# A change to a kernel

A Trainium2 kernel in raw Bass. Each change is traced through the code before it is run; then its result is given, and at the end why.

## The inputs

From the reference program:

~~~python
kernel_name = 'mk_perceiver_d2_seqx_r8_4d8f72'
~~~

The reference program's inputs, by name, type and shape:

~~~text
x: float32 [32, 64, 128]
ctx_1024: float32 [32, 128, 128]
mask_Bx1xSxS2_ik1: int32 [32, 1, 64, 128]
L0_xattn_WQ: float32 [128, 1024]
L0_xattn_WK: float32 [128, 1024]
L0_xattn_WV: float32 [128, 1024]
L0_xattn_WO: float32 [1024, 128]
L0_xattn_bO: float32 [128]
L0_attn_scale1: float32 [128]
L0_attn_scale2: float32 [128]
L0_attn_gamma: float32 [128]
L0_attn_qkv_w: float32 [384, 128]
L0_attn_proj_w: float32 [128, 128]
L0_attn_proj_b: float32 [128]
L0_attn_conv1_w: float32 [256, 128]
L0_attn_conv1_b: float32 [256]
L0_attn_conv2_w: float32 [128, 256]
L0_attn_conv2_b: float32 [128]
L0_ffn_router_w: float32 [128, 4]
L0_ffn_router_b: float32 [4]
L0_ffn_wq: float32 [4, 128, 128]
L0_ffn_bq: float32 [4, 128]
L0_ffn_wk: float32 [4, 128, 128]
L0_ffn_bk: float32 [4, 128]
L0_ffn_wv: float32 [4, 128, 128]
L0_ffn_bv: float32 [4, 128]
L0_ffn_wo: float32 [4, 128, 128]
L0_ffn_bo: float32 [4, 128]
L1_xattn_W_out: float32 [128, 128]
L1_xattn_b_out: float32 [128]
L1_attn_Wq: float32 [128, 128]
L1_attn_bq: float32 [128]
L1_attn_Wk: float32 [128, 128]
L1_attn_bk: float32 [128]
L1_attn_Wv: float32 [128, 128]
L1_attn_bv: float32 [128]
L1_attn_Wo: float32 [128, 128]
L1_attn_bo: float32 [128]
L1_attn_rel_emb: float32 [511, 8]
L1_ffn_ln1_weight: float32 [128]
L1_ffn_ln1_bias: float32 [128]
L1_ffn_ln2_weight: float32 [128]
L1_ffn_ln2_bias: float32 [128]
L1_ffn_qkv_weight: float32 [256, 128]
L1_ffn_proj_weight: float32 [128, 128]
L1_ffn_router_weight: float32 [128, 8]
L1_ffn_moe_w1: float32 [8, 128, 512]
L1_ffn_moe_w2: float32 [8, 512, 128]
~~~

## The kernel

This version passes the check below. Parts that the changes do not touch are left out, as marked.

~~~python
from contextlib import ExitStack
import concourse.bass as bass
from concourse import mybir
from concourse.alu_op_type import AluOpType as ALU
ACT = mybir.ActivationFunctionType
AX = mybir.AxisListType
F32 = mybir.dt.float32
BF16 = mybir.dt.bfloat16
I32 = mybir.dt.int32
U32 = mybir.dt.uint32
B, S, D = 32, 64, 128
KEYS = 128
# ... lines 13 to 15 left out
P = 128
TILES = B * S // P
# ... lines 18 to 23 left out
E1, TOPK, FFN = 8, 2, 512
# ... lines 25 to 28 left out
PACK = [("ident", 128), ("WQT", 1024), ("WKT", 1024), ("WVT", 1024), ("WO", 1024),
# ... lines 30 to 74 left out
def wait(eng, sem, value):
# ... lines 76 to 78 left out
    else:
        assert value.min_val > 0, "a wait in a loop has to be on a count above zero"
    eng.wait_ge(sem, value)
class Chain:
    def __init__(self, sem):
        self.sem, self.n = sem, 0
    def link(self, eng, ins):
        ins.then_inc(self.sem, 1)
        self.n += 1
        eng.wait_ge(self.sem, self.n)
def bc(ap, shape):
    return ap.broadcast_to(shape)
def build(nc, A, out):
    es = ExitStack()
    with es:
        def sb(name, shape, dt=F32):
            return es.enter_context(nc.sbuf_tensor(name, shape, dt))
        held = []
        def sems(st, prefix, names):
            got = {x: nc.alloc_semaphore(prefix + x) for x in names.split()}
            held.extend(got.values())
            return got
        def clear_semaphores():
            nc.clear_and_free_semaphores(held)
            nc.all_engine_barrier()
            held.clear()
        W = sb("W", [P, WCOLS])
        R = sb("R", [P, RCOLS])
        X = sb("X", [P, TILES, D])
        XnT = sb("XnT", [D, TILES * P])
        nhalf = sb("nhalf", [P, TILES])
        early = es.enter_context(ExitStack())
        ctx = early.enter_context(nc.sbuf_tensor("ctx", [KEYS, B, D], F32))
        ctxT = early.enter_context(nc.sbuf_tensor("ctxT", [D, B, KEYS], F32))
        def w(name, lo=0, n=None):
            o, width = OFF[name]
            return W[:, o + lo:o + (lo + n if n is not None else width)]
        def row(name, lo=0, n=None):
            o, width = ROFF[name]
            return R[:, o + lo:o + (lo + n if n is not None else width)]
        ident = w("ident")
        psS = [es.enter_context(nc.psum_tensor(f"scores{i}", [P, UCOL], F32)) for i in range(2)]
        psT = es.enter_context(nc.psum_tensor("probsT", [P, UCOL], F32))
        psO = es.enter_context(nc.psum_tensor("mixed", [P, 512], F32))
        psM = es.enter_context(nc.psum_tensor("misc", [P, 512], F32))
        def dram(name, shape, dt=F32):
            return nc.dram_tensor(name, shape, dt, kind="Internal").ap()
        shared = dict(nc=nc, A=A, out=out, es=es, early=early, sb=sb, sems=sems, W=W, R=R, X=X, XnT=XnT, ctx=ctx, ctxT=ctxT, nhalf=nhalf, w=w, row=row,
                     ident=ident, psS=psS, psT=psT, psO=psO, psM=psM, dram=dram)
        K = type("K", (), shared)
        load(K)
        stages = [stage_cross_wide, stage_linear, stage_mlp, stage_expert_attention, stage_cross_masked,
                  stage_relative, stage_causal, stage_moe]
        for f in stages:
            f(K)
            if f is stage_cross_masked:
                early.close()
            if f in (stage_mlp, stage_relative):
                clear_semaphores()
def load(K):
    nc = K.nc
    K.load = K.sems(K.es, "load_", "x weights first rest const")
    s = K.load
    with nc.Block() as block:
        @block.sync
        def _(sp):
            sp.dma_start(K.X[:, :, :], K.A["x"].rearrange("t p d -> p t d")).then_inc(s["x"], 16)
            sp.dma_start(K.W[:, 0:P], K.A["wpack"][:, 0:P]).then_inc(s["x"], 16)
            sp.dma_start(K.W[:, P:EARLY], K.A["wpack"][:, P:EARLY]).then_inc(s["weights"], 16)
            sp.dma_start(K.ctxT[:, :, :], K.A["ctxT"].rearrange("b d k -> d b k")).then_inc(s["first"], 16)
            sp.dma_start(K.ctx[:, :, :], K.A["ctx"].rearrange("b k d -> k b d")).then_inc(s["first"], 16)
            sp.dma_start(K.R[:, :], K.A["rpack"].partition_broadcast(P)).then_inc(s["first"], 16)
            sp.dma_start(K.W[:, EARLY:], K.A["wpack"][:, EARLY:]).then_inc(s["rest"], 16)
            sp.wait_ge(s["x"], 32)
        @block.gpsimd
        def _(pool):
            pool.memset(K.nhalf[:, :], -0.5).then_inc(s["const"], 1)
            pool.wait_ge(s["const"], 1)
def norm_stats(dve, stats, st6, mv, src, groups, var_ready):
    for t in range(TILES):
        last = dve.bn_stats(st6[:, t, :], src[:, t, :])
    last.then_inc(stats, 1)
    dve.wait_ge(stats, 1)
    for t in range(TILES):
# ... lines 163 to 168 stand in the diff
    groups = TILES // G
    src = K.X if src is None else src
    with ExitStack() as st:
        s = K.sems(st, tag, "stats scaled var vareps rstd normed turned copied logits logitsout xT")
        sb = lambda n, sh: st.enter_context(nc.sbuf_tensor(tag + n, sh, F32))
        st6, mv, rstd = sb("st6", [P, TILES, 6]), sb("mv", [P, TILES, 2]), sb("rstd", [P, TILES])
        xn = sb("xn", [P, TILES, D]) if keep is None else keep
        xT = sb("xT", [P, 2, G * P])
        with nc.Block() as block:
            @block.vector
            def _(dve):
                def logits(g):
                    dve.wait_ge(s["logits"], g + 1)
                    dve.tensor_copy(router[2][:, g * G:(g + 1) * G, :],
                                    K.psO[:, 0:G * router[1]].rearrange("p (g e) -> p g e", g=G)).then_inc(s["logitsout"], 1)
                norm_stats(dve, s["stats"], st6, mv, src, groups, s["var"])
                for g in range(groups):
                    dve.wait_ge(s["rstd"], g + 1)
                    for t in range(g * G, (g + 1) * G):
                        last = dve.tensor_scalar(xn[:, t, :], src[:, t, :], mv[:, t, 0:1], rstd[:, t:t + 1],
                                                 ALU.subtract, ALU.mult)
                    if affine is not None:
                        rows = xn[:, g * G:(g + 1) * G, :]
                        for i, (op, v) in enumerate(((ALU.mult, affine[0]), (ALU.add, affine[1]))):
                            last.then_inc(s["scaled"], 1)
                            dve.wait_ge(s["scaled"], 2 * g + i + 1)
                            last = dve.tensor_tensor(rows, rows, bc(K.row(v).unsqueeze(1), [P, G, D]), op)
                    last.then_inc(s["normed"], 1)
                    if router is not None and g:
                        logits(g - 1)
                if router is not None:
# ... lines 200 to 205 stand in the diff
                    for i in range(G):
                        last = pe.transpose(K.psS[g % 2][:, i * P:(i + 1) * P], xn[:, g * G + i, :], K.ident)
                    last.then_inc(s["turned"], 1)
                    if router is not None:
                        pe.wait_ge(s["xT"], g + 1)
                        wait(pe, s["logitsout"], g)
                        for i in range(G):
# ... lines 213 to 218 stand in the diff
                    act.wait_ge(s["turned"], g + 1)
                    if router is not None:
                        wait(act, s["logits"], g - 1)
                        act.copy(xT[:, g % 2, :], K.psS[g % 2][:, 0:G * P]).then_inc(s["xT"], 1)
                    act.copy(K.XnT[:, g * G * P:(g + 1) * G * P], K.psS[g % 2][:, 0:G * P]).then_inc(s["copied"], 1)
            @block.gpsimd
            def _(pool):
                for g in range(groups):
                    tiles = slice(g * G, (g + 1) * G)
                    pool.wait_ge(s["var"], g + 1)
                    pool.tensor_scalar(rstd[:, tiles], mv[:, tiles, 1], LN_EPS, None, ALU.add).then_inc(s["vareps"], 1)
                    pool.wait_ge(s["vareps"], g + 1)
                    pool.tensor_tensor(rstd[:, tiles], rstd[:, tiles], K.nhalf[:, tiles], ALU.pow).then_inc(s["rstd"], 1)
UNIT_SEMS = "scored maxed shifted exped turned tcopied mixed recip normed "
class Attention:
    def __init__(self, K, st, s, tag, total, keys, scale, cols=UCOL):
        self.K, self.s, self.total, self.keys, self.scale, self.cols = K, s, total, keys, scale, cols
        self.groups = cols // keys
        nc = K.nc
        self.P = st.enter_context(nc.sbuf_tensor(tag + "P", [P, 2, cols], F32))
        self.PT = st.enter_context(nc.sbuf_tensor(tag + "PT", [P, 2, cols], F32))
        self.mx = st.enter_context(nc.sbuf_tensor(tag + "mx", [P, 2, self.groups], F32))
        self.banks = (cols + 511) // 512
    def scores_free(self, pe, a):
        wait(pe, self.s["shifted" if self.bias is None else "biased"], a.n - 1)
    def shift(self, dve, a):
        if not a.inside(self.total):
            return
        s, g = self.s, self.groups
        sc = self.K.psS[a.up][:, 0:self.cols].rearrange("p (g k) -> p g k", g=g)
        pr = self.P[:, a.up, :].rearrange("p (g k) -> p g k", g=g)
        mx = self.mx[:, a.up, :]
        top = bc(mx.unsqueeze(2), [P, g, self.keys])
        dve.wait_ge(s["scored"], a.n + 1)
        if self.bias is not None:
            wait(dve, s["turned"], (a.n - 1) * self.banks)
            self.bias(dve, a, pr, sc).then_inc(s["biased"], 1)
            dve.wait_ge(s["biased"], a.n + 1)
            sc = pr
        wait(dve, s["shifted"], a.n - 1)
        dve.tensor_reduce(mx, sc, AX.X, ALU.max).then_inc(s["maxed"], 1)
        if self.bias is None:
            wait(dve, s["turned"], (a.n - 1) * self.banks)
        dve.wait_ge(s["maxed"], a.n + 1)
        dve.tensor_tensor(pr, sc, top, ALU.subtract).then_inc(s["shifted"], 1)
    def exp(self, act, a):
        if not a.inside(self.total):
            return
        act.wait_ge(self.s["shifted"], a.n + 1)
        act.activation(self.P[:, a.up, :], self.P[:, a.up, :], ACT.Exp, scale=self.scale).then_inc(self.s["exped"], 1)
    def turn(self, pe, a):
        if not a.inside(self.total):
            return
        pe.wait_ge(self.s["exped"], a.n + 1)
        for b in range(self.banks):
            wait(pe, self.s["tcopied"], (a.n - 1) * self.banks + b + 1)
            for c in range(4):
                i = 4 * b + c
                last = pe.transpose(self.K.psT[:, i * P:(i + 1) * P], self.P[:, a.up, i * P:(i + 1) * P], self.K.ident)
            last.then_inc(self.s["turned"], 1)
    def tcopy(self, act, a):
        if not a.inside(self.total):
            return
        for b in range(self.banks):
            act.wait_ge(self.s["turned"], a.n * self.banks + b + 1)
            wait(act, self.s[self.reader[0]], (a.n - 1) * self.reader[1])
            act.copy(self.PT[:, a.up, b * 512:(b + 1) * 512], self.K.psT[:, b * 512:(b + 1) * 512]).then_inc(
                self.s["tcopied"], 1)
    bias = None
    reader = "mixed", 1
def stage_cross_wide(K):
    layer_norm(K, "n1_")
    nc, w = K.nc, K.w
    with ExitStack() as st:
        s = K.sems(st, "c1_", UNIT_SEMS + "chain cin pre preout gt gtout read rtout scaled y yout xin")
        sb = lambda n, sh, dt=F32: st.enter_context(nc.sbuf_tensor("c1_" + n, sh, dt))
        AQ = sb("AQ", [P, HEADS, D])
        VO = sb("VO", [P, HEADS, D])
        xs = sb("xs", [P, 2, P])
        GT = sb("GT", [P, 2, TB, HEADS, S])
# ... lines 299 to 304 left out
        M = K.psM
        at.reader = "read", 2
        ahead = [K.psM, K.psO]
# ... lines 308 to 477 left out
def bank_views(K):
    return [K.psS[0][:, 0:512], K.psS[0][:, 512:1024], K.psS[1][:, 0:512], K.psS[1][:, 512:1024],
            K.psT[:, 0:512], K.psT[:, 512:1024], K.psO[:, :], K.psM[:, :]]
def stage_linear(K):
# ... lines 482 to 484 left out
    K.Xmid = K.early.enter_context(nc.sbuf_tensor("Xmid", [P, TILES, D], F32))
    with ExitStack() as st:
# ... lines 487 to 501 left out
        with nc.Block() as block:
# ... lines 503 to 654 left out
            def _(pe):
                def turn(a):
# ... lines 657 to 660 left out
                    for i in range(G):
                        last = pe.transpose(pT[:, i * P:(i + 1) * P], xn[:, a.par, i, :], K.ident)
# ... lines 663 to 672 left out
                def oturn(a):
# ... lines 674 to 677 left out
                    for i in range(G):
                        last = pe.transpose(pO[:, i * P:(i + 1) * P], o[:, a.par, i, :], K.ident)
# ... lines 680 to 722 left out
def stage_mlp(K):
# ... lines 724 to 726 left out
    with ExitStack() as st:
# ... lines 728 to 736 left out
        with nc.Block() as block:
# ... lines 738 to 822 left out
            def _(pe):
                def turn(a):
# ... lines 825 to 828 left out
                    for i in range(G):
                        last = pe.transpose(pT[a.par][:, i * P:(i + 1) * P], xn[:, a.par, i, :], K.ident)
# ... lines 831 to 839 left out
                def down(a):
                    if not inside(a):
                        return
                    pe.wait_ge(s["gelu"], 2 * (a.n + 1))
                    wait(pe, s["ya"], a.n - 1)
                    for i in range(G):
                        for c in range(2):
                            last = pe.matmul(pY[a.par][:, i * D:(i + 1) * D], hT[:, a.par, c, i * P:(i + 1) * P],
                                             w("conv2T", c * P, P), start=(c == 0), stop=(c == 1))
                    last.then_inc(s["y"], 1)
                def step(a):
                    down(a.plus(-1))
                    up(a)
                    turn(a.plus(1))
                pe.wait_ge(s["weights"], 1)
                turn(At(0, 0, 1))
                run_units(pe, 1, GROUPS, step, 1)
def rank_columns(dve, ch, rank, less, l, E):
    ch.link(dve, dve.memset(less[:, :, :, :], 0.0))
    shape = [P, TILES, E]
    for e in range(E):
        le = l[:, :, e:e + 1]
        if e + 1 < E:
            last = dve.tensor_tensor(less[:, :, e + 1:, e], l[:, :, e + 1:], bc(le, [P, TILES, E - e - 1]), ALU.is_le)
        if e:
            last = dve.tensor_tensor(less[:, :, 0:e, e], l[:, :, 0:e], bc(le, [P, TILES, e]), ALU.is_lt)
    ch.link(dve, last)
    ch.link(dve, dve.tensor_reduce(rank, less[:, :, :, :], AX.X, ALU.add))
def stage_expert_attention(K):
    nc, w, row = K.nc, K.w, K.row
    K.late = K.sems(K.es, "late_", "context")
    K.mask = K.early.enter_context(nc.sbuf_tensor("mask", [P, TILES, KEYS], I32))
    K.ctxS = K.early.enter_context(nc.sbuf_tensor("ctxS", [P, TILES, 2, KEYS], F32))
    with ExitStack() as keep:
        rt = lambda n, sh, dt=F32: keep.enter_context(nc.sbuf_tensor("e3_" + n, sh, dt))
        logits = rt("logits", [P, TILES, E0])
        layer_norm(K, "n3_", router=(w("rw"), E0, logits))
        wtok = rt("wtok", [P, TILES, E0])
        neg, batch = rt("neg", [P, TILES * E0, S], BF16), rt("batch", [P, P], BF16)
        Vbd = rt("Vbd", [P, 2, E0, PAIRS, TB, 2, HD + 1])
        bvb = rt("bvb", [P, E0, P])
        with ExitStack() as st:
            s = K.sems(st, "r3_", "chain shifted exped negated turned copied stored row cleared zeroed batch biases")
            sb = lambda n, sh, dt=F32: st.enter_context(nc.sbuf_tensor("r3_" + n, sh, dt))
            mx, ex, rank = sb("mx", [P, TILES]), sb("ex", [P, TILES, E0]), sb("rank", [P, TILES, E0])
            less, negm = sb("less", [P, TILES, E0, E0]), sb("negm", [P, TILES * E0])
            negT = sb("negT", [TILES * E0, P], BF16)
            scratch = K.dram("hbm_negT", (TB, TILES * E0, S), BF16)
            with nc.Block() as block:
                @block.vector
                def _(dve):
                    ch = Chain(s["chain"])
                    ch.link(dve, dve.tensor_tensor(logits[:, :, :], logits[:, :, :],
                                                   bc(row("rb").unsqueeze(1), [P, TILES, E0]), ALU.add))
                    ch.link(dve, dve.tensor_reduce(mx[:, :], logits[:, :, :], AX.X, ALU.max))
                    dve.tensor_tensor(ex[:, :, :], logits[:, :, :], bc(mx[:, :].unsqueeze(2), [P, TILES, E0]),
                                      ALU.subtract).then_inc(s["shifted"], 1)
                    rank_columns(dve, ch, rank[:, :, :], less, logits, E0)
                    ch.link(dve, dve.tensor_scalar(rank[:, :, :], rank[:, :, :], float(TOPK), None, ALU.is_lt))
                    dve.tensor_scalar(negm[:, :], rank[:, :, :].rearrange("p t e -> p (t e)"), 1.0, -NEG0, ALU.subtract,
                                      ALU.mult).then_inc(s["negated"], 1)
                    dve.wait_ge(s["exped"], 1)
                    ch.link(dve, dve.tensor_reduce(mx[:, :], ex[:, :, :], AX.X, ALU.add))
                    ch.link(dve, dve.reciprocal(mx[:, :], mx[:, :]))
                    ch.link(dve, dve.tensor_tensor(ex[:, :, :], ex[:, :, :], rank[:, :, :], ALU.mult))
                    ch.link(dve, dve.tensor_tensor(wtok[:, :, :], ex[:, :, :], bc(mx[:, :].unsqueeze(2), [P, TILES, E0]),
                                                   ALU.mult))
                @block.gpsimd
                def _(pool):
                    pool.memset(neg[:, :, :].rearrange("p r k -> p (r k)").bitcast(F32), 0.0).then_inc(s["cleared"], 1)
                    pool.memset(Vbd[:, :, :, :, :, :, :], 0.0).then_inc(s["zeroed"], 1)
                    pool.wait_ge(s["zeroed"], 1)
                    for hh in range(2):
                        pool.memset(Vbd[64 * hh:64 * hh + 64, :, :, :, :, hh, HD].rearrange("p x e c b -> p (x e c b)"), 1.0).then_inc(
                            s["zeroed"], 1)
                        pool.wait_ge(s["zeroed"], hh + 2)
                @block.tensor
                def _(pe):
                    for e in range(E0):
                        last = pe.transpose(K.psO[:, e * P:(e + 1) * P], row("bv", e * D, D), K.ident)
# ... lines 920 to 925 stand in the diff
                    act.activation(ex[:, :, :], ex[:, :, :], ACT.Exp).then_inc(s["exped"], 1)
                    act.wait_ge(s["turned"], 1)
                    act.copy(negT[:, :], K.psM[0:TILES * E0, 0:P]).then_inc(s["copied"], 1)
                    act.wait_ge(s["biases"], 1)
                    act.copy(bvb[:, :, :], K.psO[:, :].rearrange("p (e d) -> p e d", e=E0))
                    act.wait_ge(s["batch"], 16)
                    act.copy(batch[:, :], w("batch"))
                @block.sync
                def _(sp):
                    lo = OFF["batch"][0]
                    sp.dma_start(K.W[64:64 + TB, lo:lo + P], K.A["wpack"][0:TB, lo:lo + P]).then_inc(s["batch"], 16)
                    sp.wait_ge(s["copied"], 1)
                    sp.dma_start(scratch.rearrange("b r k -> r b k"), negT[:, :].rearrange("r (b k) -> r b k", b=TB)).then_inc(
                        s["stored"], 16)
                    sp.wait_ge(s["stored"], 16)
                    sp.wait_ge(s["cleared"], 1)
                    for r in range(2):
                        sp.dma_start(neg[64 * r:64 * r + TB, :, :], scratch).then_inc(s["row"], 16)
                    sp.wait_ge(s["row"], 32)
                    sp.dma_start(K.mask[:, :, :], K.A["mask"].rearrange("t p k -> p t k")).then_inc(K.late["context"], 16)
                    sp.dma_start(K.ctxS[:, :, :, :], K.A["ctxS"]).then_inc(K.late["context"], 16)
        with ExitStack() as st:
            s = K.sems(st, "e3_", "bias biasout scored maxed shifted exped turned tcopied mixed wo recip normed "
                                  "q qout k kout v vout kbd weighted oT oTc wb ysum xsum")
            sb = lambda n, sh, dt=F32: st.enter_context(nc.sbuf_tensor("e3_" + n, sh, dt))
            U, TOTAL, TILE_S = E0, TILES * E0, 4
            QT, Ks = sb("QT", [P, 2, E0, P]), sb("Ks", [P, 2, E0, P])
            RK = sb("RK", [P, 2, TB, 8, S])
            Pr, PT = sb("P", [P, 2, UCOL]), sb("PT", [P, 2, UCOL])
            mx = sb("mx", [P, 2, HEADS])
            rl, o = sb("rl", [P, 2, PAIRS, 2]), sb("o", [P, 2, E0, D])
            oT, ya = sb("oT", [D, E0, P]), sb("ya", [P, D])
            boe, wb, yb = sb("boe", [P, E0, D]), sb("wb", [P, E0, D]), sb("yb", [P, 2, D])
            M = K.psM
            xs = lambda t: K.XnT[:, t * P:(t + 1) * P]
            with nc.Block() as block:
                @block.gpsimd
                def _(pool):
                    def keys(n):
                        if n >= TOTAL:
                            return
                        t, e = divmod(n, U)
                        pool.wait_ge(s["kout"], t + 1)
                        wait(pool, s["scored"], TILE_S * (n - 1))
                        pool.tensor_tensor(RK[:, n % 2, :, :, :],
                                           bc(Ks[:, t % 2, e, :].rearrange("p (b k) -> p b k", b=TB).unsqueeze(2), [P, TB, 8, S]),
                                           bc(w("mask8").unsqueeze(1).unsqueeze(3), [P, TB, 8, S]), ALU.mult).then_inc(
                                               s["kbd"], 1)
                    def weigh(t):
                        pool.wait_ge(s["normed"], U * (t + 1))
                        ob = o[:, t % 2, :, :]
                        pool.tensor_tensor(ob, ob, bc(wtok[:, t, :].unsqueeze(2), [P, E0, D]), ALU.mult).then_inc(
                            s["weighted"], 1)
                    def biases(t):
                        wait(pool, s["wb"], 3 * t)
                        pool.tensor_tensor(wb[:, :, :], boe[:, :, :], bc(wtok[:, t, :].unsqueeze(2), [P, E0, D]),
                                           ALU.mult).then_inc(s["wb"], 1)
                        pool.wait_ge(s["wb"], 3 * t + 1)
                        pool.tensor_tensor(wb[:, 0:2, :], wb[:, 0:2, :], wb[:, 2:4, :], ALU.add).then_inc(s["wb"], 1)
                        pool.wait_ge(s["wb"], 3 * t + 2)
                        wait(pool, s["ysum"], t - 1)
                        pool.tensor_tensor(yb[:, t % 2, :], wb[:, 0, :], wb[:, 1, :], ALU.add).then_inc(s["wb"], 1)
                    keys(0)
                    pool.wait_ge(s["biasout"], 1)
                    for n in range(TOTAL + U):
                        t, u = divmod(n, U)
                        keys(n + 1)
                        if u == 1 and t >= 1:
                            weigh(t - 1)
                        if u == 2 and t >= 1:
                            biases(t - 1)
                @block.tensor
                def _(pe):
                    def biases():
                        for e in range(E0):
                            last = pe.matmul(M[:, e * P:(e + 1) * P], bvb[:, e, :], w("wo", e * D, D), start=True, stop=True)
                        last.then_inc(s["bias"], 1)
                    def queries(t):
                        if t >= TILES:
                            return
# ... lines 1006 to 1041 left out
                    def turn(n):
# ... lines 1043 to 1045 left out
                        for half in range(2):
                            wait(pe, s["tcopied"], 2 * (n - 1) + half + 1)
                            for c in range(4 * half, 4 * half + 4):
                                last = pe.transpose(K.psT[:, c * P:(c + 1) * P], Pr[:, n % 2, c * P:(c + 1) * P], K.ident)
# ... lines 1050 to 1073 left out
                    def oturn(t):
# ... lines 1075 to 1078 left out
                        for e in range(E0):
                            last = pe.transpose(M[:, e * P:(e + 1) * P], o[:, t % 2, e, :], K.ident)
# ... lines 1081 to 1206 left out
def stage_cross_masked(K):
    layer_norm(K, "n4_")
    nc, w, row = K.nc, K.w, K.row
    with ExitStack() as st:
# ... lines 1211 to 1219 left out
        M = K.psM
        with nc.Block() as block:
# ... lines 1222 to 1248 left out
            def _(pe):
# ... lines 1250 to 1279 left out
                def oturn(a):
# ... lines 1281 to 1284 left out
                    pe.transpose(M[:, 0:P], o[:, a.par, :], K.ident).then_inc(s["oT"], 1)
# ... lines 1286 to 1323 left out
            def _(dve):
                dve.wait_ge(K.late["context"], 32)
                dve.tensor_copy(identb[:, :], K.ident).then_inc(s["masked"], 1)
# ... lines 1327 to 1360 left out
def project(K, tag, QT, KT, V, wq, wk, wv, bq=None, bk=None, bv=None):
# ... lines 1362 to 1417 left out
def stage_relative(K):
    layer_norm(K, "n5_")
    nc, w, row = K.nc, K.w, K.row
    with ExitStack() as keep:
# ... lines 1422 to 1480 left out
        with ExitStack() as st:
# ... lines 1482 to 1491 left out
            M = K.psM
# ... lines 1493 to 1496 left out
            with nc.Block() as block:
# ... lines 1498 to 1525 left out
                def _(pe):
# ... lines 1527 to 1553 left out
                    def oturn(a):
# ... lines 1555 to 1558 left out
                        pe.transpose(M[:, 0:P], o[:, a.par, :], K.ident).then_inc(s["oT"], 1)
# ... lines 1560 to 1700 left out
def stage_causal(K):
    nc, w, row = K.nc, K.w, K.row
    K.H = K.es.enter_context(nc.sbuf_tensor("H", [P, TILES, D], F32))
# ... lines 1704 to 1706 left out
    with ExitStack() as st:
# ... lines 1708 to 1716 left out
        Pr, PT, mx = sb("P", [P, 2, UCOL]), sb("PT", [P, 2, UCOL]), sb("mx", [P, 2, 32])
# ... lines 1718 to 1721 left out
        with nc.Block() as block:
# ... lines 1723 to 1738 left out
            def _(pe):
# ... lines 1740 to 1773 left out
                def turn(n):
# ... lines 1775 to 1777 left out
                    for half in range(2):
                        wait(pe, s["tcopied"], 2 * (n - 1) + half + 1)
                        for c in range(4 * half, 4 * half + 4):
                            last = pe.transpose(K.psT[:, c * P:(c + 1) * P], Pr[:, n % 2, c * P:(c + 1) * P], K.ident)
# ... lines 1782 to 1802 left out
                def out(n):
# ... lines 1804 to 1807 left out
                    for x in range(T2):
                        last = pe.matmul(K.psM[:, x * P:(x + 1) * P], oT[:, n % 2, x * P:(x + 1) * P], w("proj5T"), start=True,
# ... lines 1810 to 1851 left out
            def _(dve):
# ... lines 1853 to 1879 left out
                def finish(n):
# ... lines 1881 to 1885 left out
                    dve.tensor_tensor(K.H[:, tiles, :], K.psM[:, 0:256].rearrange("p (t d) -> p t d", t=T2), K.H[:, tiles, :],
# ... lines 1887 to 1890 left out
                    finish(n - 4)
                    shift(n)
                    normalise(n - 2)
    regroup(K, "b6_", [(K.X, K.X), (K.H, K.H)], True)
def stage_moe(K):
    nc, w, row = K.nc, K.w, K.row
    SPARE = SLOTS
    xe = K.dram("hbm_slots", (SLOTS + TOPK * TILES * P, D))
    ye = K.dram("hbm_results", (SLOTS, D))
    with ExitStack() as keep:
        rt = lambda n, sh, dt=F32: keep.enter_context(nc.sbuf_tensor("f7_" + n, sh, dt))
        logits, X2 = rt("logits", [P, TILES, E1]), rt("X2", [P, TILES, D])
        layer_norm(K, "n7_", router=(w("rw5"), E1, logits), keep=X2, src=K.H, affine=("ln2w", "ln2b"))
        weight = rt("weight", [P, TOPK, TILES])
        into, back = rt("into", [P, TOPK, TILES], U32), rt("back", [P, TOPK, TILES], U32)
        with ExitStack() as st:
            s = K.sems(st, "r7_", "chain shifted exped counted summed zeroed zstored placed scattered")
            sb = lambda n, sh, dt=F32: st.enter_context(nc.sbuf_tensor("r7_" + n, sh, dt))
            mx, ex, rank = sb("mx", [P, TILES]), sb("ex", [P, TILES, E1]), sb("rank", [P, TILES, E1])
            less, pick = sb("less", [P, TILES, E1, E1]), sb("pick", [P, TOPK, TILES, E1])
            count, run = sb("count", [P, TILES, E1]), sb("run", [P, 2, TILES, E1])
            pos, tmp = sb("pos", [P, 2, TILES, E1]), sb("tmp", [P, TOPK, 3, TILES, E1])
            picked, fits = sb("picked", [P, TOPK, 3, TILES]), sb("fits", [P, TOPK, TILES])
            idx, zero = sb("idx", [P, TOPK, 2, TILES]), sb("zero", [P, D])
            TE = [P, TILES, E1]
            with nc.Block() as block:
                @block.vector
                def _(dve):
                    ch = Chain(s["chain"])
                    dve.memset(zero[:, :], 0.0).then_inc(s["zeroed"], 1)
                    ch.link(dve, dve.tensor_reduce(mx[:, :], logits[:, :, :], AX.X, ALU.max))
                    dve.tensor_tensor(ex[:, :, :], logits[:, :, :], bc(mx[:, :].unsqueeze(2), TE), ALU.subtract).then_inc(
                        s["shifted"], 1)
                    rank_columns(dve, ch, rank[:, :, :], less, logits, E1)
                    for k in range(TOPK):
                        last = dve.tensor_scalar(pick[:, k, :, :], rank[:, :, :], float(k), None, ALU.is_equal)
                    ch.link(dve, last)
                    dve.tensor_tensor(count[:, :, :], pick[:, 0, :, :], pick[:, 1, :, :], ALU.add).then_inc(s["counted"], 1)
                    dve.wait_ge(s["summed"], 1)
                    total = K.psM[:, 0:P].rearrange("p (t e) -> p t e", t=TILES)
                    ch.link(dve, dve.tensor_copy(run[:, 0, :, :], total))
                    half = 0
                    for d in (1, 2, 4, 8):
                        dve.tensor_tensor(run[:, 1 - half, d:, :], run[:, half, d:, :], run[:, half, 0:TILES - d, :], ALU.add)
                        ch.link(dve, dve.tensor_copy(run[:, 1 - half, 0:d, :], run[:, half, 0:d, :]))
                        half = 1 - half
                    ch.link(dve, dve.tensor_tensor(run[:, half, :, :], run[:, half, :, :], total, ALU.subtract))
                    before = K.psO[:, 0:P].rearrange("p (t e) -> p t e", t=TILES)
                    ch.link(dve, dve.tensor_tensor(pos[:, 0, :, :], run[:, half, :, :], before, ALU.add))
                    ch.link(dve, dve.tensor_scalar(run[:, half, 0, :], w("expert"), float(CAP), None, ALU.mult))
                    ch.link(dve, dve.tensor_tensor(pos[:, 1, :, :], pos[:, 0, :, :],
                                                   bc(run[:, half, 0, :].unsqueeze(1), TE), ALU.add))
                    dve.wait_ge(s["exped"], 1)
                    for k in range(TOPK):
                        for i, v in enumerate((pos[:, 0, :, :], pos[:, 1, :, :], ex[:, :, :])):
                            last = dve.tensor_tensor(tmp[:, k, i, :, :], pick[:, k, :, :], v, ALU.mult)
                    ch.link(dve, last)
                    ch.link(dve, dve.tensor_reduce(picked[:, :, :, :], tmp[:, :, :, :, :], AX.X, ALU.add))
                    ch.link(dve, dve.tensor_scalar(fits[:, :, :], picked[:, :, 0, :], float(CAP), None, ALU.is_lt))
                    ch.link(dve, dve.tensor_tensor(idx[:, :, 1, :], picked[:, :, 1, :], fits[:, :, :], ALU.mult))
                    for k in range(TOPK):
                        last = dve.tensor_scalar(idx[:, k, 0, :], w("token"), float(SPARE + k * TILES * P), None, ALU.add)
                    ch.link(dve, last)
                    ch.link(dve, dve.tensor_scalar(tmp[:, :, 0, :, 0], fits[:, :, :], -1.0, 1.0, ALU.mult, ALU.add))
                    ch.link(dve, dve.tensor_tensor(idx[:, :, 0, :], idx[:, :, 0, :], tmp[:, :, 0, :, 0], ALU.mult))
                    ch.link(dve, dve.tensor_tensor(idx[:, :, 0, :], idx[:, :, 0, :], idx[:, :, 1, :], ALU.add))
                    dve.tensor_copy(back[:, :, :], idx[:, :, 1, :])
                    dve.tensor_copy(into[:, :, :], idx[:, :, 0, :]).then_inc(s["placed"], 1)
                    ch.link(dve, dve.tensor_tensor(mx[:, :], picked[:, 0, 2, :], picked[:, 1, 2, :], ALU.add))
                    ch.link(dve, dve.reciprocal(mx[:, :], mx[:, :]))
                    ch.link(dve, dve.tensor_tensor(weight[:, :, :], picked[:, :, 2, :],
                                                   bc(mx[:, :].unsqueeze(1), [P, TOPK, TILES]), ALU.mult))
                    ch.link(dve, dve.tensor_tensor(weight[:, :, :], weight[:, :, :], fits[:, :, :], ALU.mult))
                @block.scalar
                def _(act):
                    act.wait_ge(s["shifted"], 1)
                    act.activation(ex[:, :, :], ex[:, :, :], ACT.Exp).then_inc(s["exped"], 1)
                @block.tensor
                def _(pe):
                    pe.wait_ge(s["counted"], 1)
# ... lines 1971 to 1976 stand in the diff
                    sp.dma_start(xe[0:SLOTS, :].rearrange("(p r) d -> p r d", p=P),
                                 bc(zero[:, :].unsqueeze(1), [P, SLOTS // P, D])).then_inc(s["zstored"], 16)
                @block.gpsimd
                def _(pool):
                    pool.wait_ge(s["placed"], 1)
                    pool.wait_ge(s["zstored"], 16)
                    for t in range(TILES):
                        for k in range(TOPK):
                            pool.indirect_dma_start(xe, bass.IndirectOffsetOnAxis(ap=into[:, k, t:t + 1], axis=0),
                                                    X2[:, t, :], None).then_inc(s["scattered"], 16)
                    pool.wait_ge(s["scattered"], 16 * TILES * TOPK)
        with ExitStack() as st:
            s = K.sems(st, "e7_", "xin0 xin1 w1in0 w1in1 w2in0 w2in1 turned xT h gelu y yout stored0 stored1")
            sb = lambda n, sh, dt=F32: st.enter_context(nc.sbuf_tensor("e7_" + n, sh, dt))
            R, FC = CAP // P, FFN // P
            xin, xT = sb("xin", [P, 2, R, D]), sb("xT", [D, 2, CAP])
            w1, w2 = sb("w1", [D, 2, FFN]), sb("w2", [P, 2, FC, D])
            hT, yo = sb("hT", [P, 2, FC, CAP]), sb("yo", [P, 2, R, D])
            psH = [K.psS[1], K.psT]
            def experts(eng, step):
                for e in range(2):
                    step(e, e, 0, True)
                for p in range(1, E1 // 2 - 1):
                    for j in range(2):
                        step(p * 2 + j, j, p, True)
                for j in range(2):
                    step(E1 - 2 + j, j, E1 // 2 - 1, j == 0)
            with nc.Block() as block:
                @block.sync
                def _(sp):
                    def value(x):
                        return x if isinstance(x, int) else sp.snap(x)
                    def load(e, par):
                        used = [value(e - 1), value(FC * (e - 1)), value(e - 1)]
                        src = [value(e * (CAP * D)), value(e * (D * FFN)), value(e * (FFN * D))]
                        wait(sp, s["turned"], used[0])
                        sp.dma_start(xin[:, par, :, :], bass.AP(xe.tensor, src[0], [[D, P], [P * D, R], [1, D]])).then_inc(
                            s[f"xin{par}"], 16)
                        wait(sp, s["h"], used[1])
                        sp.dma_start(w1[:, par, :], bass.AP(K.A["w1"].tensor, src[1], [[FFN, D], [1, FFN]])).then_inc(
                            s[f"w1in{par}"], 16)
                        wait(sp, s["y"], used[2])
                        sp.dma_start(w2[:, par, :, :], bass.AP(K.A["w2"].tensor, src[2], [[FC * D, P], [D, FC], [1, D]])).then_inc(
                            s[f"w2in{par}"], 16)
                    def store(e, par):
                        ready, dst = value(e + 1), value(e * (CAP * D))
                        sp.wait_ge(s["yout"], ready)
                        sp.dma_start(bass.AP(ye.tensor, dst, [[D, P], [P * D, R], [1, D]]), yo[:, par, :, :]).then_inc(
                            s[f"stored{par}"], 16)
                    load(0, 0)
                    load(1, 1)
                    store(0, 0)
                    for p in range(1, E1 // 2):
                        load(p * 2, 0)
                        store(p * 2 - 1, 1)
                        load(p * 2 + 1, 1)
                        store(p * 2, 0)
                    store(E1 - 1, 1)
                    for par in range(2):
                        sp.wait_ge(s[f"stored{par}"], 16 * E1 // 2)
                @block.tensor
                def _(pe):
                    def turn(e, par, used):
                        pe.wait_ge(s[f"xin{par}"], 16 * (used + 1))
                        wait(pe, s["xT"], e)
                        for r in range(R):
                            last = pe.transpose(K.psS[0][:, r * P:(r + 1) * P], xin[:, par, r, :], K.ident)
                        last.then_inc(s["turned"], 1)
                    def step(e, par, used, more):
                        pe.wait_ge(s["xT"], e + 1)
                        pe.wait_ge(s[f"w1in{par}"], 16 * (used + 1))
                        for f in range(FC):
                            wait(pe, s["gelu"], FC * e + f - 1)
                            for lo, n in ((0, 512), (512, CAP - 512)):
                                last = pe.matmul(psH[f % 2][:, lo:lo + n], w1[:, par, f * P:(f + 1) * P],
                                                 xT[:, par, lo:lo + n], start=True, stop=True)
                            last.then_inc(s["h"], 1)
                        if more:
                            turn(e + 1, 1 - par, used + par)
                        pe.wait_ge(s["gelu"], FC * (e + 1))
                        pe.wait_ge(s[f"w2in{par}"], 16 * (used + 1))
                        wait(pe, s["yout"], e)
                        for r in range(R):
                            dst = K.psO[:, r * D:(r + 1) * D] if r < 4 else K.psM[:, 0:D]
# ... lines 2061 to 2075 left out
                def _(dve):
# ... lines 2077 to 2080 left out
                    def step(e, par, used, more):
# ... lines 2082 to 2086 left out
                        dve.tensor_copy(yo[:, par, 4, :], K.psM[:, 0:D]).then_inc(s["yout"], 1)
                    rows_in(0, 0)
                    experts(dve, step)
        with ExitStack() as st:
            s = K.sems(st, "f7_", "gathered0 gathered1 gathered2 gathered3 weighted added stored")
            got = st.enter_context(nc.sbuf_tensor("f7_got", [P, TILES, TOPK, D], F32))
            PARTS = 4
            per = TILES // PARTS
            with nc.Block() as block:
                @block.gpsimd
                def _(pool):
                    for t in range(TILES):
                        for k in range(TOPK):
# ... lines 2100 to 2103 left out
                def _(dve):
                    for part in range(PARTS):
                        tiles = slice(part * per, (part + 1) * per)
                        dve.wait_ge(s[f"gathered{part}"], 16 * per * TOPK)
                        for k in range(TOPK):
# ... lines 2109 to 2112 left out
                        for k in range(TOPK):
                            dve.tensor_tensor(K.X[:, tiles, :], K.X[:, tiles, :], got[:, tiles, k, :], ALU.add).then_inc(
                                s["added"], 1)
                            dve.wait_ge(s["added"], TOPK * part + k + 1)
                @block.sync
                def _(sp):
                    dst = K.out.rearrange("(t b) q d -> (b q) t d", b=TB)
                    for part in range(PARTS):
                        tiles = slice(part * per, (part + 1) * per)
                        sp.wait_ge(s["added"], TOPK * (part + 1))
                        sp.dma_start(dst[:, tiles, :], K.X[:, tiles, :]).then_inc(s["stored"], 16)
                    sp.wait_ge(s["stored"], 16 * PARTS)
def kernel(**inputs):
# ... lines 2126 to 2128 left out
    I = {k: np.asarray(v) for k, v in inputs.items()}
# ... lines 2130 to 2136 left out
    pack = {
        "WQT": chunked(I["L0_xattn_WQ"].T, 8), "WKT": chunked(I["L0_xattn_WK"].T, 8), "WVT": chunked(I["L0_xattn_WV"].T, 8),
        "WO": chunked(I["L0_xattn_WO"], 8),
        "ident": np.eye(P, dtype=f), "headmask": (p[:, None] // HD == np.arange(HEADS)).astype(f),
# ... lines 2141 to 2182 left out
~~~

## The check

Each version is built for the chip and then run in the instruction-level simulator with its race detector on. The run must end, and the outputs must be finite and agree with the reference within bounds. A version can fail by a data race, a semaphore race, a deadlock, NaN or inf, wrong values, a read of memory that it has not written, or a refusal by the build. The simulator fills memory that was never written with NaN and refuses most reads of bytes that still belong to an earlier tile. The race detector takes semaphore waits and drains, with what follows from them, as order. Queue order serves between TensorE's matmuls and transposes, except in the row-tile case below; on another engine it does not order a compute instruction's write after an earlier compute instruction's read, whatever the distance. It also counts as data races, when nothing orders them, two engines on one PSUM bank and 32-partition quadrant, reads included; two matmuls from different row tiles of one tiling mode into one bank and quadrant; and two Pool instructions in which different Q7 cores both read or both write the same 16 partitions, the cores being counted from each operand's start partition. A wait on an engine's compute instruction covers its earlier compute instructions. Most reads of SBUF or PSUM bytes last written under another tensor's name are refused, padding included.

## Change 1, to the kernel above

~~~diff
--- before.py
+++ after.py
@@ -163,6 +163,10 @@
         last = dve.bn_aggr(mv[:, t, :], st6[:, t, :])
         if (t + 1) % (TILES // groups) == 0:
             last.then_inc(var_ready, 1)
+def keep_warm(K, pe, count):
+    for _ in range(count):
+        pe.matmul(K.psM[:, 0:256].rearrange("p (a b) -> p a b", a=2), K.ident, bc(K.ident.unsqueeze(1), [P, 2, P]),
+                  start=True, stop=True)
 def layer_norm(K, tag, router=None, keep=None, src=None, affine=None):
     nc = K.nc
     G = 4
@@ -200,6 +204,7 @@
                     logits(groups - 1)
             @block.tensor
             def _(pe):
+                keep_warm(K, pe, 4)
                 for g in range(groups):
                     pe.wait_ge(s["normed"], g + 1)
                     wait(pe, s["copied"], g - 1)
@@ -213,6 +218,7 @@
                             last = pe.matmul(K.psO[:, i * router[1]:(i + 1) * router[1]], xT[:, g % 2, i * P:(i + 1) * P],
                                              router[0], start=True, stop=True)
                         last.then_inc(s["logits"], 1)
+                    keep_warm(K, pe, 2)
             @block.scalar
             def _(act):
                 for g in range(groups):
@@ -920,6 +926,8 @@
                     last.then_inc(s["biases"], 1)
                     pe.wait_ge(s["negated"], 1)
                     pe.transpose(K.psM[0:TILES * E0, 0:P], negm[:, :], K.ident).then_inc(s["turned"], 1)
+                    pe.wait_ge(s["copied"], 1)
+                    keep_warm(K, pe, 10)
                 @block.scalar
                 def _(act):
                     act.wait_ge(s["shifted"], 1)
@@ -1971,6 +1979,8 @@
                     cnt = count[:, :, :].rearrange("p t e -> p (t e)")
                     pe.matmul(K.psO[:, 0:P], w("tri"), cnt, start=True, stop=True)
                     pe.matmul(K.psM[:, 0:P], w("ones"), cnt, start=True, stop=True).then_inc(s["summed"], 1)
+                    pe.wait_ge(s["scattered"], 16 * TILES * TOPK - 16 * 6)
+                    keep_warm(K, pe, 10)
                 @block.sync
                 def _(sp):
                     sp.wait_ge(s["zeroed"], 1)
~~~

### Trace

1. Diff in order.
   - New `keep_warm(K, pe, count)`: matmuls into `K.psM[:, 0:256]`, both operands `K.ident`, `start=True, stop=True`, no increment.
   - `layer_norm`, tensor queue: 4 such matmuls before the loop.
   - Same loop: 2 more at the end of each g.
   - r3 block of `stage_expert_attention`: a PE wait on `s["copied"]` ≥ 1, then 10 matmuls.
   - r7 block of `stage_moe`: a PE wait on `s["scattered"]` ≥ `16 * TILES * TOPK - 16 * 6`, then 10 matmuls.

2. Legality of the matmul. Stationary is `K.ident`, [128,128] in SBUF; moving is the same tensor with a zero step, [128,2,128], 256 columns. The output is 256 fp32 = 1024 bytes, in one 2 KiB bank. The Trainium skill's PSUM page limits a matmul to one bank, 512 columns, fp32 out. Partition dim 0 is untouched by the broadcast. Legal.

3. Is `ident` written before its first read? It lies in `W[:, 0:P]`, loaded by the second DMA on `s["x"]`; SP waits for 32, the total of both DMAs on that semaphore, before the load block ends. The first `layer_norm` ("n1_") already transposes with it. Its writer comes first.

4. `layer_norm`: does anyone else touch psM? Transposes go to `K.psS[g % 2]`, router logits to `K.psO`, ACT reads psS, DVE reads psO. With UCOL 1024 (the bank views split psS and psT at 512 and 1024), psS takes four banks, psT two, psO and psM one each: eight, so psM shares no bank. For groups = 16/4 = 4: 4 matmuls first, then 2 after g=0, 1, 2, 3, twelve in all, on one queue and one full row tile. Nothing reads them.

5. Could the last two matmuls collide with the next block's users of psM? In r3, r7 and the e3 `biases`, the first psM access is PE's own, later on the same queue, and a reader's wait on that later PE instruction covers these. Going in, readers of psM in the block before are separated by the block boundary, on which the existing psS and psO reuse also rests; the boundary's own code is not printed. No printed access breaks it.

6. r3. PE transposes `negm` into `K.psM[0:TILES * E0, 0:P]`, TILES·E0 = 64 rows, and raises `turned`; ACT waits for it, copies to `negT`, raises `copied` by 1. Is the overwrite ordered after that read? PE waits for `copied` ≥ 1, the only increment. ACT's path to it needs `shifted` and `turned`, both earlier than the new wait, so no cycle. SP also waits on `copied`; two waiters on one single increment are harmless.

7. r7, the reads of psM. `total` is read by `tensor_copy(run...)` and by the later `ALU.subtract`, both closed by chain links. `into` with `placed` comes after them; Pool waits for `placed` before its first scatter. Every increment of `scattered` therefore follows both reads, and the bytes of psM are safe whichever increments count.

8. r7, the wait itself. TILES·TOPK = 32 scatters, each `.then_inc(s["scattered"], 16)`, total 512. The new threshold is 512 − 96 = 416, or 26 completions. Pool issues all 32 with no wait between: t=0,k=0 first, t=8,k=0 in the middle, t=15,k=1 last. Which 26 meet 416? The Trainium skill's DMA page says nothing orders DMAs over the 16 engines, completion is not FIFO, and with several in flight on one semaphore an intermediate count can be filled by a later DMA's early completions. So 416 can be met by partial increments of up to 32 DMAs. The existing `pool.wait_ge(s["scattered"], 16 * TILES * TOPK)` takes the full 512 and has no such choice.

9. Is that partial wait elsewhere in the printed code? Gathers have `gathered0` to `gathered3`, each waited at 16·4·2 = 128, its share; `xin0`/`xin1` are separate; `stored` is waited at its total 64. No printed DMA wait is on a part of a batch in flight. The new one is.

10. Deadlock in r7: 416 is reached without PE, since `summed` was raised before the wait. It ends.

11. Weighing: the psM traffic is ordered everywhere printed and the values stay right. What remains is the wait at 416 against 32 unordered increments, present on every schedule because all scatters are issued without a wait between. The forecast is a semaphore race on `r7_scattered`; a pass would need the detector to treat one Pool queue's DMA completions as ordered.

Verdict before the run: it fails with a semaphore race (chance of passing: 23 in 100).

### Result

The version failed with a semaphore race.

~~~text
SemaphoreRace: PE (I-15280) waits for semaphore $160 r7_scattered >= 416, which can be met by Pool (I-15300) (incremented it to 16), Pool (I-15303) (incremented it to 32), Pool (I-15306) (incremented it to 48), Pool (I-15309) (incremented it to 64), Pool (I-15312) (incremented it to 80), Pool (I-15315) (incremented it to 96), Pool (I-15318) (incremented it to 112), Pool (I-15321) (incremented it to 128), Pool (I-15324) (incremented it to 144), Pool (I-15327) (incremented it to 160), Pool (I-15330) (incremented it to 176), Pool (I-15333) (incremented it to 192), Pool (I-15336) (incremented it to 208), Pool (I-15339) (incremented it to 224), Pool (I-15342) (incremented it to 240), Pool (I-15345) (incremented it to 256), Pool (I-15348) (incremented it to 272), Pool (I-15351) (incremented it to 288), Pool (I-15354) (incremented it to 304), Pool (I-15357) (incremented it to 320), Pool (I-1536
~~~

## Trying a fix

Steps 8 and 9 found this: PE's wait on `r7_scattered` >= 416 is the message's wait, and its Pool increments are the unordered scatters, the list being cut at 320. A repair must make 416 a full total; giving the last six scatters their own semaphore keeps the early start.

~~~diff
--- before.py
+++ after.py
@@ -1913,5 +1913,5 @@
         into, back = rt("into", [P, TOPK, TILES], U32), rt("back", [P, TOPK, TILES], U32)
         with ExitStack() as st:
-            s = K.sems(st, "r7_", "chain shifted exped counted summed zeroed zstored placed scattered")
+            s = K.sems(st, "r7_", "chain shifted exped counted summed zeroed zstored placed scattered tail")
             sb = lambda n, sh, dt=F32: st.enter_context(nc.sbuf_tensor("r7_" + n, sh, dt))
             mx, ex, rank = sb("mx", [P, TILES]), sb("ex", [P, TILES, E1]), sb("rank", [P, TILES, E1])
@@ -1994,6 +1994,8 @@
                         for k in range(TOPK):
                             pool.indirect_dma_start(xe, bass.IndirectOffsetOnAxis(ap=into[:, k, t:t + 1], axis=0),
-                                                    X2[:, t, :], None).then_inc(s["scattered"], 16)
-                    pool.wait_ge(s["scattered"], 16 * TILES * TOPK)
+                                                    X2[:, t, :], None).then_inc(
+                                                        s["scattered" if t < TILES - 3 else "tail"], 16)
+                    pool.wait_ge(s["scattered"], 16 * TILES * TOPK - 16 * 6)
+                    pool.wait_ge(s["tail"], 16 * 6)
         with ExitStack() as st:
             s = K.sems(st, "e7_", "xin0 xin1 w1in0 w1in1 w2in0 w2in1 turned xT h gelu y yout stored0 stored1")
~~~

With `t < TILES - 3`, 13 tiles times 2 scatters raise `scattered` to exactly 416, so PE and Pool both need every increment. The other 6 raise `tail` to 96, and Pool waits for both totals, so all 32 are still covered. Both reads of `total` precede `placed`. The risks are one more semaphore, which has to fit in the pool, and a hidden race between the warm-up matmuls and an unprinted user of psM; both look small. Chance of passing: 91 in 100.

The patched version passed the check.

The run confirms that the wait at 416 passes once 416 is the full total of the first 26 scatters, and that the ten matmuls behind it disturb no other user of psM; the patched version was not run on a chip. The patch cures the fault and keeps all the warm-up. It was not the only repair, as "must" above suggests: a wait for all 512 on the undivided semaphore would also leave no choice of increments, but PE would then wait for every scatter. It costs one semaphore, and PE now needs those 26 scatters in particular. No other printed wait needs mending.

## Why change 1 failed

The message reports that PE's wait for 416 can be met by different increments of the scatters. The six scatters that 416 does not count are ordered neither after PE's wait nor after the 26 that it counts, so their increments may help to meet it. This agrees with the Trainium skill's DMA page: nothing orders DMAs across the 16 engines, and an intermediate value does not tell which bytes have landed. Before the change the only wait on that semaphore was Pool's, for the full total after the loop, which leaves no choice of increments.

On a chip the ambiguity is real, but the code makes it harmless here: the matmuls behind the wait read only `K.ident` and write `psM[:, 0:256]`. Both DVE reads of `total` precede `placed`, hence every scatter, so any 26 increments leave those bytes safe. Only the moment of the warming would vary. Not run on a chip.

The trace in hindsight. The forecast was right. Step 8 decided it; step 9 separated this wait from the others printed, and step 7 rightly found the psM bytes safe, which the patched version bears out, since it keeps the r7 matmuls and passes. Recounted: 16/4 = 4 groups, 4 + 2·4 = 12 matmuls, 64 transposed rows, gather share 16·4·2 = 128. Step 5 rested on block-boundary code that is not printed; the patched version keeps the `layer_norm`, r3 and r7 matmuls, so the checker accepts them. Step 4 took UCOL as 1024 from the bank views, its definition being left out.

To carry over. When a wait is added on a semaphore that several DMAs in flight raise, check that every increment which its value does not count is ordered after the wait, or after the increments that it does count; a value part-way through an unordered batch can be met by different increments, even if what follows the wait needs none of the data.
